# A change to a kernel

A Trainium2 kernel in raw Bass. Each change is traced through the code before it is run; then its result is given, and at the end why.

## The inputs

From the reference program:

~~~python
kernel_name = 'mk_gnn_preln_d1_gnn_r8_f48694'
_drawn_inputs = setup_inputs
def setup_inputs(seed: int=0):
    np.random.seed(seed)
    _w = jnp.asarray
    def _rec_inputs():
        import jax
        import jax.numpy as jnp
        _gk = jax.random.key(seed)
        x = -0.0003713 + 1 * jax.random.normal(jax.random.fold_in(_gk, 1), (12500, 128), jnp.float32)
        src = jax.random.randint(jax.random.fold_in(_gk, 2), (200000,), 0, 12500, jnp.int32)
        dst = jax.random.randint(jax.random.fold_in(_gk, 3), (200000,), 0, 12500, jnp.int32)
        _o = jnp.argsort(dst, stable=True)
        src = src[_o]
        dst = dst[_o]
        edge_attr_48 = -4.21973e-05 + 0.999841 * jax.random.normal(jax.random.fold_in(_gk, 11), (200000, 48), jnp.float32)
        return (x, src, dst, edge_attr_48)
    x, src, dst, edge_attr_48 = _rec_inputs()
    def _L0_gnn_setup():
        import jax, jax.numpy as jnp
        import numpy as np
        N_NODES = 12500
        N_EDGES = 200000
        NODE_DIM = 128
        EDGE_DIM = 48
        HID = 256
        OUT_DIM = 128
        IN_DIM = NODE_DIM + EDGE_DIM
        key = jax.random.key(seed)
        ks = jax.random.split(key, 10)
        def glorot(k, fan_in, fan_out):
            s = (6.0 / (fan_in + fan_out)) ** 0.5
            return jax.random.uniform(k, (fan_in, fan_out), jnp.float32, -s, s)
        return {'x': jax.random.normal(ks[0], (N_NODES, NODE_DIM), jnp.float32), 'edge_attr': jax.random.normal(ks[1], (N_EDGES, EDGE_DIM), jnp.float32), 'edge_index': jax.random.randint(ks[2], (2, N_EDGES), 0, N_NODES, jnp.int64), 'W1': glorot(ks[3], IN_DIM, HID), 'b1': jnp.zeros((HID,), jnp.float32), 'W2': glorot(ks[4], HID, HID), 'b2': jnp.zeros((HID,), jnp.float32), 'W3': glorot(ks[5], HID, OUT_DIM), 'b3': jnp.zeros((OUT_DIM,), jnp.float32)}
    _L0_gnn_all = _L0_gnn_setup()
    _L0_gnn_in = {k: v for k, v in _L0_gnn_all.items() if k in ('W1', 'b1', 'W2', 'b2', 'W3', 'b3')}
    del _L0_gnn_all
    return {'x': x, 'src': src, 'dst': dst, 'edge_attr_48': edge_attr_48, 'L0_gnn_W1': _L0_gnn_in['W1'], 'L0_gnn_b1': _L0_gnn_in['b1'], 'L0_gnn_W2': _L0_gnn_in['W2'], 'L0_gnn_b2': _L0_gnn_in['b2'], 'L0_gnn_W3': _L0_gnn_in['W3'], 'L0_gnn_b3': _L0_gnn_in['b3']}
def setup_inputs(seed=0):
    import zlib
    import numpy as np
    out = dict(_drawn_inputs(seed))
    spreads = {'L0_gnn_b1': (0.0, 0.273), 'L0_gnn_b2': (0.0, 0.1), 'L0_gnn_b3': (0.0, 0.1)}
    factors = {}
    for name, (base, spread) in spreads.items():
        noise = np.random.default_rng([zlib.crc32(name.encode()), seed]).standard_normal(out[name].shape)
        drawn = base * np.exp(spread * noise) if base else spread * noise
        out[name] = jnp.asarray(drawn.astype(out[name].dtype))
    for name, factor in factors.items():
        out[name] = (out[name] * factor).astype(out[name].dtype)
    return out
~~~

## The kernel

This version passes the check below. Parts that the changes do not touch are left out, as marked.

~~~python
from contextlib import ExitStack
import concourse.bass as bass
from concourse import mybir
ALU = mybir.AluOpType
ACT = mybir.ActivationFunctionType
AX = mybir.AxisListType
F32 = mybir.dt.float32
F32R = mybir.dt.float32r
I32 = mybir.dt.int32
def gnn_kernel(nc, x, dst, edge_attr, W1, b1, W2, b2, W3, b3, out):
    N, D = x.shape
    E, ED = edge_attr.shape
    HID = W1.shape[1]
    P = 128
    M = HID // P
    EPS = 1e-5
    PER = 4
    GROUP = P * PER
    NG = -(-E // GROUP)
    TAIL_P = (E - (NG - 1) * GROUP) // PER
    NPG = GROUP * N // E
    GPT = 14
    HALF = GPT // 2
    TILE = NPG * GPT
    TP = TILE // PER
    NT = -(-N // TILE)
    LAST_P = (N - (NT - 1) * TILE) // PER
    BANK = 512
    OVER = BANK - TILE
    WINDOW = 42
    REACH = (WINDOW - 1) / 2
    EARLY = 3
    SLACK = EARLY * NPG
    ROWS = 4
    FULL_ROWS = NG // P
    LAST_G = NG - FULL_ROWS * P
    FAR = float(1 << 20)
    ROW2 = 64
    MAGIC = 1.5 * 2.0 ** 23
# ... lines 40 to 45 stand in the diff
        n = min(HALF, NG - g0)
        return n, min(n, NG - 1 - g0)
    def nodes_p(t):
        return LAST_P if isinstance(t, int) and t == NT - 1 else TP
    with ExitStack() as ctx:
        def sb(name, shape, dt=F32):
            return ctx.enter_context(nc.sbuf_tensor(name, shape, dt))
        def ps(name, shape, dt=F32):
            return ctx.enter_context(nc.psum_tensor(name, shape, dt))
        def sem(name):
            return ctx.enter_context(nc.semaphore(name))
        w1x_hi = sb("w1x_hi", [D, HID], F32R)
        w1x_lo = sb("w1x_lo", [D, HID], F32R)
        w1e_hi = sb("w1e_hi", [ROW2 + ED, HID], F32R)
        w1e_lo = sb("w1e_lo", [ROW2 + ED, HID], F32R)
        w2_hi = sb("w2_hi", [P, M, HID], F32R)
        w2_lo = sb("w2_lo", [P, M, HID], F32R)
        w3 = sb("w3", [P, M, D])
# ... lines 64 to 68 left out
        ident = sb("ident", [P, P])
        one = sb("one", [P, 1])
        window_i = sb("window_i", [P, WINDOW], I32)
        window = sb("window", [P, WINDOW])
        minus_half = sb("minus_half", [P, PER])
        dst_rows = sb("dst_rows", [P, ROWS, GROUP], I32)
# ... lines 75 to 84 stand in the diff
        raw = sb("raw", [P, 4, HALF, PER, ED])
# ... lines 86 to 92 stand in the diff
        stats = sb("stats", [P, PER, 6])
        meanvar = sb("meanvar", [P, 2, PER, 2])
        vareps = sb("vareps", [P, PER])
        rstd = sb("rstd", [P, 2, PER])
        nmr = sb("nmr", [P, 2, PER])
        xn = sb("xn", [P, 2, PER, D])
        resid = sb("resid", [P, 2, PER, D])
# ... lines 100 to 102 left out
        agg_hilo = sb("agg_hilo", [ROW2 + ED, TILE], F32R)
# ... lines 104 to 107 left out
        ones = resid[:, 1, 0, :]
        out_t = sb("out_t", [P, 2, PER, D])
        load_w = out_t[:, :, :, :].rearrange("p k q d -> p (k q d)")
        w2_in = load_w[:, 0:M * HID].rearrange("p (m n) -> p m n", m=M)
        w1x_in = load_w[:, M * HID:(M + 1) * HID]
# ... lines 113 to 121 stand in the diff
        tp = ps("tp", [P, BANK])
# ... lines 123 to 133 stand in the diff
        s_relrow = sem("rel_rows_ready")
        s_relT = sem("rel_transposed")
        s_rel = sem("rel_ready")
# ... lines 137 to 142 left out
        s_carry0 = sem("carry_zeroed")
        s_carry0_act = sem("carry_zeroed_by_act")
        s_edges = [sem(f"edges_loaded{k}") for k in range(4)]
        s_onehot = sem("onehot_ready")
        s_summed = sem("half_summed")
        s_closed = sem("bank_closed")
        s_clear = sem("bank_clear")
        s_agg = sem("agg_ready")
        s_agg_hi = sem("agg_hi_ready")
        s_agg_lo = sem("agg_lo_ready")
        s_w_hi = sem("weights_hi_ready")
        s_w_lo = sem("weights_lo_ready")
        s_carried = sem("overhang_carried")
        s_x = [sem(f"x_loaded{k}") for k in range(2)]
        s_stats = sem("stats_ready")
        s_mv = sem("meanvar_ready")
        s_eps = sem("vareps_ready")
        s_rstd = sem("rstd_ready")
        s_nmr = sem("minus_mean_rstd_ready")
        s_plain = sem("resid_without_b3")
        s_xn = sem("xn_ready")
# ... lines 164 to 177 left out
        def wait(eng, s, count):
            if isinstance(count, int) and count <= 0:
# ... lines 180 to 186 stand in the diff
                    step(i + u, u)
            for i in range(LOOP_END, STEPS):
                step(i, i % 2)
        def where_invalid(eng, engine_type, body):
            eng.wait_ge(s_off, 1)
            _, (flag,) = nc.values_load_multi_w_load_instructions(
                any_invalid[0:1, 0:1], engines=[engine_type], min_val=0, max_val=NG,
                skip_runtime_bounds_check_because="it counts groups")
            with eng.If(flag):
                body()
        def has(i, lag, count):
            return not isinstance(i, int) or 0 <= i - lag < count
        def slot_turn(i, parity):
            return (i - parity) // 2 + 1
# ... lines 201 to 215 stand in the diff
                wait(sp, s_summed, 2 * (i - 2) + half + 1)
                e0 = (i * GPT + half * HALF) * GROUP
                sp.dma_start(raw[:, slot, 0:full].rearrange("p g j d -> p g (j d)"),
                             edge_attr[bass.ds(e0, full * GROUP), :].rearrange(
                                 "(g p j) d -> p g (j d)", p=P, j=PER)).then_inc(s_edges[slot], 16)
                if full < n:
                    sp.dma_start(raw[0:TAIL_P, slot, full].rearrange("p j d -> p (j d)"),
                                 edge_attr[E - TAIL_P * PER:E, :].rearrange(
                                     "(p j) d -> p (j d)", j=PER)).then_inc(s_edges[slot], 16)
            def load_x(t, parity):
                wait(sp, s_plain, t - 1)
                np_ = nodes_p(t)
                of = x[bass.ds(t * TILE, np_ * PER), :].rearrange("(q p) d -> p q d", q=PER)
                for a, b in ([(0, TP)] if np_ == TP else [(0, 96), (96, np_)]):
                    sp.dma_start(x_t[a:b, parity], of[a:b]).then_inc(s_x[parity], 16)
            def store(t, parity):
                sp.wait_ge(s_out, t + 1)
                np_ = nodes_p(t)
# ... lines 234 to 254 stand in the diff
                                 edge_attr[bass.ds(gr * GROUP, rows * PER), :].rearrange(
                                     "(p j) d -> p (j d)", j=PER)).then_inc(s_gen_raw, 16)
                load(0, P)
                with sp.Fori(1, NG - 1) as gr:
                    sp.wait_ge(s_gen_sum, gr * NT)
                    load(gr, P)
                sp.wait_ge(s_gen_sum, (NG - 1) * NT)
                load(NG - 1, TAIL_P)
            where_invalid(sp, mybir.EngineType.SP, general_loads)
# ... lines 264 to 270 stand in the diff
                if has(i, 2, NT):
                    store(i - 2, parity)
# ... lines 273 to 333 stand in the diff
                act.wait_ge(s_nmr, i + 1)
                wait(act, s_tp, i - 1)
                wait(act, s_plain, i - 1)
                for q in range(PER):
                    ln = act.activation(xn[0:np_, parity, q, :], x_t[0:np_, parity, q, :], ACT.Identity,
                                        bias=nmr[0:np_, parity, q:q + 1], scale=rstd[0:np_, parity, q:q + 1])
                ln.then_inc(s_xn, 1)
# ... lines 341 to 357 left out
            def activate1(t):
                n = PER * nodes_p(t)
                for m in range(M):
                    act.wait_ge(s_z1, M * t + m + 1)
                    wait(act, s_h1_lo, M * (t - 1) + m + 1)
# ... lines 363 to 365 left out
                    wait(act, s_z2, M * t)
                    act.activation(h1_hi[:, m, 0:n], h1[:, m, 0:n], ACT.Copy).then_inc(s_h1_hi, 1)
# ... lines 368 to 373 stand in the diff
                if has(i, 1, NT):
                    split_agg(i - 1)
                if has(i, 0, NT):
                    normalize(i, parity)
                if has(i, 2, NT):
# ... lines 379 to 384 stand in the diff
            links = [0]
            def link(*together):
                links[0] += len(together)
# ... lines 388 to 425 stand in the diff
                wait(dve, s_eps, i)
                wait(dve, s_nmr, i - 1)
                for q in range(PER):
                    st = dve.bn_stats(stats[0:np_, q, :], x_t[0:np_, parity, q, :])
                st.then_inc(s_stats, 1)
            def aggregate_stats(i, parity):
                np_ = nodes_p(i)
                for q in range(PER):
                    mv = dve.bn_aggr(meanvar[0:np_, parity, q, :], stats[0:np_, q, :])
                mv.then_inc(s_mv, 1)
                dve.wait_ge(s_mv, i + 1)
                wait(dve, s_rstd, i)
                dve.tensor_scalar(vareps[0:np_, :], meanvar[0:np_, parity, :, 1], EPS, None,
                                  ALU.add).then_inc(s_eps, 1)
            def shift_of_norm(i, parity):
                np_ = nodes_p(i)
                dve.wait_ge(s_rstd, i + 1)
                wait(dve, s_xn, i - 1)
                dve.scalar_tensor_tensor(nmr[0:np_, parity], meanvar[0:np_, parity, :, 0], -1.0,
                                         rstd[0:np_, parity], ALU.mult, ALU.mult).then_inc(s_nmr, 1)
            def onehot_of(i, parity, half):
                n, _ = groups_of(i, half)
                slot = 2 * parity + half
                cols = rel[:, :, :].rearrange("p g j -> p (g j)")[
                    :, bass.ds((i * GPT + half * HALF) * PER, n * PER)]
                return dve.tensor_tensor(onehot[:, slot, 0:n * PER, :],
                                         window[:, :].unsqueeze(1).broadcast_to([P, n * PER, WINDOW]),
                                         cols.unsqueeze(2).broadcast_to([P, n * PER, WINDOW]), ALU.is_equal)
# ... lines 454 to 479 stand in the diff
                def step_of(ins):
                    chain[0] += 1
                    ins.then_inc(s_gen_chain, 1)
                    dve.wait_ge(s_gen_chain, chain[0])
                def turn(rounds, into, shift, sign):
# ... lines 485 to 488 left out
                    dve.wait_ge(s_gen_relT, ROWS * (rounds + 1))
# ... lines 490 to 493 left out
                    step_of(ins)
                dve.wait_ge(s_relT, ROWS)
# ... lines 496 to 509 stand in the diff
                        "p g j -> p (g j)")).then_inc(s_gen_chain, 1)
                    with dve.Fori(0, NT) as n:
                        dve.wait_ge(s_gen_chain, gr * (2 * NT + 1) + 2 * n + 1 + before)
# ... lines 513 to 568 left out
            def add_b3(t, parity):
                np_ = nodes_p(t)
                dve.wait_ge(s_plain, t + 1)
                if isinstance(t, int) and t == 0:
                    dve.wait_ge(s_const, CONSTS)
                dve.tensor_tensor(resid[0:np_, parity], resid[0:np_, parity],
                                  b3r[0:np_, :].unsqueeze(1).broadcast_to([np_, PER, D]),
                                  ALU.add).then_inc(s_resid, 1)
            def finish(t, parity):
                np_ = nodes_p(t)
                dve.wait_ge(s_z3, t + 1)
                dve.wait_ge(s_resid, t + 1)
# ... lines 581 to 594 stand in the diff
                if has(i, 0, NT):
                    load_stats(i, parity)
                if has(i, 1, NT):
                    carry_over(i - 1, 1 - parity)
                if has(i, 0, NT):
                    dve.wait_ge(s_stats, i + 1)
# ... lines 601 to 604 left out
                if has(i, 1, NT):
                    relu_lo(i - 1)
# ... lines 607 to 614 stand in the diff
                    add_x(i - 1, 1 - parity)
# ... lines 616 to 618 left out
                if has(i, 2, NT):
                    finish(i - 2, parity)
# ... lines 621 to 644 stand in the diff
                        pe.wait_ge(s_gen_rows, ROWS * rounds + c + 1)
# ... lines 646 to 650 left out
                def group(gr, rows):
                    with pe.Fori(0, NT) as n:
                        pe.wait_ge(s_gen_raw, (gr + 1) * 16)
                        pe.wait_ge(s_gen_onehot, gr * NT + n + 1)
                        for j in range(PER):
                            mm = pe.matmul(z3[0:ED, :, :].rearrange("p q d -> p (q d)")[:, 0:TILE],
                                           gen_raw[0:rows, j, :], gen_onehot[0:rows, j, :],
                                           start=(j == 0), stop=(j == PER - 1))
                        mm.then_inc(s_gen_sum, 1)
# ... lines 660 to 662 left out
            def offsets_of(i):
                count = sum(groups_of(i, half)[0] for half in range(2))
                _, offsets = nc.values_load_multi_w_load_instructions(
                    offset_row[0:1, bass.ds(i * GPT, count)], engines=[mybir.EngineType.PE],
# ... lines 667 to 675 stand in the diff
                sum_groups(i, parity, 0, offsets[0:HALF])
                sum_groups(i, parity, 1, offsets[HALF:])
            def sum_groups(i, parity, half, offsets):
                n, full = groups_of(i, half)
                slot = 2 * parity + half
                pe.wait_ge(s_edges[slot], 16 * slot_turn(i, parity) + (16 if full < n else 0))
                pe.wait_ge(s_onehot, 2 * i + half + 1)
                for k in range(n):
                    group = half * HALF + k
                    rows = P if k < full else TAIL_P
                    if group == GPT - EARLY and has(i, -1, NT):
                        pe.wait_ge(s_clear, i + 2)
                    for j in range(PER):
                        mm = pe.matmul(banks[0:ED, bass.ds(offsets[k], WINDOW)],
                                       raw[0:rows, slot, k, j, :], onehot[0:rows, slot, k * PER + j, :],
                                       start=False, stop=True, skip_group_check=True)
                    if group == EARLY - 1 and has(i, 1, NT):
                        mm.then_inc(s_closed, 1)
                mm.then_inc(s_summed, 1)
            def transposes(t, parity):
                np_ = nodes_p(t)
                pe.wait_ge(s_xn, t + 1)
                wait(pe, s_hT_lo, t)
                for q in range(PER):
                    tr = pe.transpose(tp[:, q * np_:(q + 1) * np_], xn[0:np_, parity, q, :],
                                      ident[0:np_, 0:np_])
                tr.then_inc(s_tp, 1)
            def layer1(t):
                n = PER * nodes_p(t)
                pe.wait_ge(s_hT_lo, t + 1)
                wait(pe, s_h1, M * t)
# ... lines 707 to 712 stand in the diff
                    pe.matmul(z1[:, m, 0:n], w1x_hi[:, cols], hT_hi[:, 0:n], start=True, stop=False)
                    pe.matmul(z1[:, m, 0:n], w1x_lo[:, cols], hT_hi[:, 0:n], start=False, stop=False)
# ... lines 715 to 746 left out
            def step(i, parity):
                if has(i, 1, NT):
                    layer1(i - 1)
                if has(i, -1, NT):
                    offsets = offsets_of(i + 1)
# ... lines 752 to 755 left out
                if has(i, -1, NT):
# ... lines 757 to 763 stand in the diff
    import numpy as _np
# ... lines 765 to 777 left out
~~~

## The check

Each version is built for the chip and then run in the instruction-level simulator with its race detector on. The run must end, and the outputs must be finite and agree with the reference within bounds. A version can fail by a data race, a semaphore race, a deadlock, NaN or inf, wrong values, a read of memory that it has not written, or a refusal by the build. The simulator fills memory that was never written with NaN and refuses most reads of bytes that still belong to an earlier tile.

## Change 1, to the kernel above

~~~diff
--- before.py
+++ after.py
@@ -40,6 +40,7 @@
     assert N * GROUP == NPG * E and E % PER == 0 and N % PER == 0
     assert WINDOW <= OVER and FULL_ROWS == ROWS - 1
     LOOP_FIRST, LOOP_END = 4, 24
+    WARM0, WARM1, WARM2 = 10, 6, 4
     STEPS = NT + 2
     def groups_of(i, half):
         g0 = i * GPT + half * HALF if isinstance(i, int) else 0
@@ -75,10 +76,12 @@
         rel_rows = sb("rel_rows", [P, ROWS, GROUP])
         farthest = sb("farthest", [P, ROWS])
         centre_i = sb("centre_i", [P, ROWS], I32)
+        first_i = sb("first_i", [P, ROWS], I32)
         g = {n: sb("g_" + n, [P, ROWS]) for n in (
-            "base", "middle", "centre", "drift", "ok1", "ok2", "ok3", "valid", "invalid",
-            "tile", "tilet", "tile_half", "pair", "parity", "offset", "offset2", "offset3",
-            "at_centre", "instead", "placed", "shift")}
+            "base", "middle", "minus_middle", "centre", "tilet", "tile", "tile_half", "pair", "parity",
+            "begin", "in_tile", "at_centre", "other", "if_before", "if_behind", "from_centre",
+            "drift", "place", "before", "behind", "moved1", "moved2", "moved3", "ok1", "ok2", "ok3",
+            "valid", "invalid", "far", "chosen", "placed", "shift")}
         rel = sb("rel", [P, NG, PER])
         offset_row = sb("offset_row", [1, ROWS * P], I32)
         any_invalid = sb("any_invalid", [1, 1], I32)
@@ -86,7 +89,7 @@
         onehot = sb("onehot", [P, 4, HALF * PER, WINDOW])
         agg_carry = sb("agg_carry", [ED, NT * TILE + OVER])
         POOL_ZEROS = 5 * TILE
-        ACT_ZEROS = (POOL_ZEROS, 16 * TILE, 22 * TILE, NT * TILE + OVER)
+        ACT_ZEROS = (POOL_ZEROS, 10 * TILE, 15 * TILE, 21 * TILE, NT * TILE + OVER)
         gen_onehot = onehot[:, 2:4].rearrange("p s e w -> p (s e w)")[:, 0:PER * TILE].rearrange(
             "p (j n) -> p j n", j=PER)
         x_t = sb("x_t", [P, 2, PER, D])
@@ -113,9 +116,8 @@
         w1e_in = load_w[0:ROW2 + ED, (M + 1) * HID:(M + 2) * HID]
         gen_rel = h[:, :, :].rearrange("p m n -> p (m n)")[:, 0:NG * PER].rearrange(
             "p (g j) -> p g j", j=PER)
-        tables = xn[:, :, :, :].rearrange("p k q d -> p (k q d)")
-        tile_cols = tables[:, 0:TILE]
-        tile_i = tables[:, TILE:2 * TILE].bitcast(I32)
+        tile_cols = xn[:, 1].rearrange("p q d -> p (q d)")[:, 0:TILE]
+        tile_i = resid[:, 1].rearrange("p q d -> p (q d)")[:, 0:TILE].bitcast(I32)
         gen_raw = resid[:, 0].rearrange("p q d -> p (q d)")[:, 0:PER * ED].rearrange("p (j d) -> p j d", j=PER)
         gen_cols = sb("gen_cols", [P, PER])
         agg_ps = ps("agg_ps", [P, 2, BANK])
@@ -123,11 +125,19 @@
         z1 = ps("z1", [P, M, BANK])
         z2 = ps("z2", [P, M, BANK])
         z3 = ps("z3", [P, PER, D])
-        row_banks = (z1[:, 0, :], z1[:, 1, :], z3[:, :, :].rearrange("p q d -> p (q d)"), tp[:, :])
+        row_banks = (z1[:, 0, :], z1[:, 1, :], z2[:, 0, :], z2[:, 1, :])
+        invalid_sum = z2[0:1, 1, 500:502]
+        s_weights = sem("weights_loaded")
         s_const = sem("const_loaded")
+        s_first = sem("first_dst_loaded")
+        s_dst0 = sem("first_dst_rows_loaded")
         s_dst = sem("dst_loaded")
         s_pool_const = sem("pool_const")
+        s_pool_zero = sem("pool_zero")
         s_idx = sem("index_step")
+        s_small0 = sem("first_offsets_placed")
+        s_small0T = sem("first_offsets_transposed")
+        s_off0 = sem("first_offsets_ready")
         s_small = sem("small_ready")
         s_smallT = sem("small_transposed")
         s_off = sem("offsets_ready")
@@ -180,7 +190,7 @@
                 return
             eng.wait_ge(s, count)
         def pipeline(eng, step):
-            for i in range(LOOP_FIRST):
+            for i in range(1, LOOP_FIRST):
                 step(i, i % 2)
             with eng.Fori(LOOP_FIRST, LOOP_END, 2) as i:
                 for u in range(2):
@@ -201,15 +211,9 @@
         @block.sync
         def _(sp):
             rows = dst[0:FULL_ROWS * P * GROUP].rearrange("(c r e) -> r c e", r=P, e=GROUP)
-            sp.dma_start(dst_rows[:, 0:FULL_ROWS, :], rows).then_inc(s_dst, 16)
             d0 = FULL_ROWS * P * GROUP
-            sp.dma_start(dst_rows[0:LAST_G - 1, FULL_ROWS, :],
-                         dst[d0:d0 + (LAST_G - 1) * GROUP].rearrange("(r e) -> r e", e=GROUP)).then_inc(s_dst, 16)
             n = TAIL_P * PER
-            sp.dma_start(dst_rows[LAST_G - 1:LAST_G, FULL_ROWS, 0:n],
-                         dst[E - n:E].rearrange("(r e) -> r e", r=1)).then_inc(s_dst, 16)
-            sp.dma_start(dst_rows[LAST_G - 1:LAST_G, FULL_ROWS, n:GROUP],
-                         dst[E - (GROUP - n):E].rearrange("(r e) -> r e", r=1)).then_inc(s_dst, 16)
+            last_rows = dst[d0:d0 + (LAST_G - 1) * GROUP].rearrange("(r e) -> r e", e=GROUP)
             def load_edges(i, parity, half):
                 n, full = groups_of(i, half)
                 slot = 2 * parity + half
@@ -234,21 +238,34 @@
                 to = out[bass.ds(t * TILE, np_ * PER), :].rearrange("(q p) d -> p q d", q=PER)
                 for a, b in ([(0, TP)] if np_ == TP else [(0, 96), (96, np_)]):
                     sp.dma_start(to[a:b], out_t[a:b, parity]).then_inc(s_stored[parity], 16)
-            sp.wait_ge(s_dst, 64)
-            for half in range(2):
-                load_edges(0, 0, half)
+            sp.dma_start(first_i[:, 0:FULL_ROWS], rows[:, :, 0], allow_slow_non_contiguous=True).then_inc(s_first, 16)
+            sp.dma_start(dst_rows[:, 0, :], rows[:, 0, :]).then_inc(s_dst0, 16)
+            sp.dma_start(first_i[0:LAST_G - 1, FULL_ROWS:ROWS], last_rows[:, 0:1],
+                         allow_slow_non_contiguous=True).then_inc(s_first, 16)
+            sp.dma_start(first_i[LAST_G - 1:LAST_G, FULL_ROWS:ROWS],
+                         dst[E - n:E - n + 1].rearrange("(r e) -> r e", r=1)).then_inc(s_first, 16)
+            load_edges(0, 0, 0)
+            sp.dma_start(dst_rows[:, 1:FULL_ROWS, :], rows[:, 1:FULL_ROWS, :]).then_inc(s_dst, 16)
+            sp.dma_start(dst_rows[0:LAST_G - 1, FULL_ROWS, :], last_rows).then_inc(s_dst, 16)
+            sp.dma_start(dst_rows[LAST_G - 1:LAST_G, FULL_ROWS, 0:n],
+                         dst[E - n:E].rearrange("(r e) -> r e", r=1)).then_inc(s_dst, 16)
+            sp.dma_start(dst_rows[LAST_G - 1:LAST_G, FULL_ROWS, n:GROUP],
+                         dst[E - (GROUP - n):E].rearrange("(r e) -> r e", r=1)).then_inc(s_dst, 16)
+            load_edges(0, 0, 1)
             load_x(0, 0)
-            sp.dma_start(w2_in, W2.rearrange("(m p) n -> p m n", p=P)).then_inc(s_const, 16)
-            sp.dma_start(w1x_in, W1[0:D, :]).then_inc(s_const, 16)
+            load_edges(1, 1, 0)
+            sp.dma_start(w2_in, W2.rearrange("(m p) n -> p m n", p=P)).then_inc(s_weights, 16)
+            sp.dma_start(w1x_in, W1[0:D, :]).then_inc(s_weights, 16)
             for a in (0, ROW2):
-                sp.dma_start(w1e_in[a:a + ED, :], W1[D:D + ED, :]).then_inc(s_const, 16)
-            sp.dma_start(w3[:, :, :], W3.rearrange("(m p) n -> p m n", p=P)).then_inc(s_const, 16)
+                sp.dma_start(w1e_in[a:a + ED, :], W1[D:D + ED, :]).then_inc(s_weights, 16)
+            load_edges(1, 1, 1)
             sp.dma_start(b1c[:, :], b1.rearrange("(m p) -> p m", p=P), allow_slow_non_contiguous=True).then_inc(s_const, 16)
             sp.dma_start(b2c[:, :], b2.rearrange("(m p) -> p m", p=P), allow_slow_non_contiguous=True).then_inc(s_const, 16)
             sp.dma_start(b3r[:, :], b3.rearrange("(r n) -> r n", r=1).broadcast_to([P, D])).then_inc(s_const, 16)
+            sp.dma_start(w3[:, :, :], W3.rearrange("(m p) n -> p m n", p=P)).then_inc(s_const, 16)
+            load_x(1, 1)
             for half in range(2):
-                load_edges(1, 1, half)
-            load_x(1, 1)
+                load_edges(2, 0, half)
             def general_loads():
                 def load(gr, rows):
                     sp.dma_start(gen_raw[0:rows].rearrange("p j d -> p (j d)"),
@@ -264,7 +281,7 @@
             def step(i, parity):
                 if has(i, -2, NT):
                     load_edges(i + 2, parity, 0)
-                if has(i, -1, NT) and not (isinstance(i, int) and i == 0):
+                if has(i, -1, NT):
                     load_x(i + 1, 1 - parity)
                 if has(i, -2, NT):
                     load_edges(i + 2, parity, 1)
@@ -273,61 +290,71 @@
             pipeline(sp, step)
             sp.wait_ge(s_stored[0], 16 * (NT // 2))
             sp.wait_ge(s_stored[1], 16 * (NT // 2 + 1))
-        CONSTS = 16 * 8
+        WEIGHTS, CONSTS = 16 * 4, 16 * 4
         @block.gpsimd
         def _(pool):
-            pool.memset(ones, 1.0).then_inc(s_pool_const, 1)
             pool.iota(window_i[:, :], pattern=[[1, WINDOW]], base=0, channel_multiplier=0).then_inc(s_pool_const, 1)
             pool.iota(centre_i[:, :], pattern=[[NPG * P, ROWS]], base=0,
                       channel_multiplier=NPG).then_inc(s_pool_const, 1)
-            pool.iota(tile_i[:, :], pattern=[[1, TILE]], base=0, channel_multiplier=0).then_inc(s_pool_const, 1)
-            pool.memset(minus_half[:, :], -0.5).then_inc(s_pool_const, 1)
-            pool.memset(one[:, :], 1.0).then_inc(s_pool_const, 1)
-            pool.memset(agg_hilo[:, :].bitcast(F32), 0.0).then_inc(s_pool_const, 1)
-            pool.memset(w1e_hi[:, :].bitcast(F32), 0.0).then_inc(s_pool_const, 1)
-            pool.memset(w1e_lo[:, :].bitcast(F32), 0.0).then_inc(s_pool_const, 1)
             pool.memset(zeros[:, :], 0.0).then_inc(s_pool_const, 1)
-            pool.wait_ge(s_pool_const, 10)
+            pool.memset(ones, 1.0).then_inc(s_pool_const, 1)
+            pool.wait_ge(s_pool_const, 4)
             pool.affine_select(out=ident[:, :], in_=ones, compare_op=ALU.is_equal, fill=0.0, base=0,
                                pattern=[[-1, P]], channel_multiplier=1).then_inc(s_pool_const, 1)
+            pool.memset(one[:, :], 1.0).then_inc(s_pool_const, 1)
+            pool.memset(minus_half[:, :], -0.5).then_inc(s_pool_const, 1)
+            pool.wait_ge(s_pool_const, 5)
+            pool.wait_ge(s_small0, 1)
+            pool.memset(agg_hilo[:, :].bitcast(F32), 0.0).then_inc(s_pool_zero, 1)
+            pool.memset(w1e_hi[:, :].bitcast(F32), 0.0).then_inc(s_pool_zero, 1)
+            pool.memset(w1e_lo[:, :].bitcast(F32), 0.0).then_inc(s_pool_zero, 1)
+            pool.iota(tile_i[:, :], pattern=[[1, TILE]], base=0, channel_multiplier=0).then_inc(s_pool_zero, 1)
             pool.memset(agg_carry[:, 0:POOL_ZEROS], 0.0).then_inc(s_carry0, 1)
+            def rstd_of(i, parity):
+                np_ = nodes_p(i)
+                pool.wait_ge(s_eps, i + 1)
+                wait(pool, s_xn, i - 1)
+                wait(pool, s_nmr, i - 1)
+                pool.tensor_tensor(rstd[0:np_, parity], vareps[0:np_, :], minus_half[0:np_, :],
+                                   ALU.pow).then_inc(s_rstd, 1)
             def step(i, parity):
                 if has(i, 0, NT):
-                    np_ = nodes_p(i)
-                    pool.wait_ge(s_eps, i + 1)
-                    wait(pool, s_xn, i - 1)
-                    wait(pool, s_nmr, i - 1)
-                    pool.tensor_tensor(rstd[0:np_, parity], vareps[0:np_, :], minus_half[0:np_, :],
-                                       ALU.pow).then_inc(s_rstd, 1)
+                    rstd_of(i, parity)
+            pool.wait_ge(s_pool_const, 7)
+            rstd_of(0, 0)
             pipeline(pool, step)
         @block.scalar
         def _(act):
             def clear_bank(k):
                 act.activation(agg_ps[0:ED, k, :], zeros[0:ED, :].broadcast_to([ED, BANK]),
                                ACT.Copy).then_inc(s_clear, 1)
-            act.wait_ge(s_pool_const, 10)
+            act.wait_ge(s_pool_const, 3)
             act.activation(silu_try[:, :], zeros[:, :], ACT.Silu)
             def clear_carry(k):
                 a, b = ACT_ZEROS[k:k + 2]
                 act.activation(agg_carry[:, a:b], zeros[0:ED, :].broadcast_to([ED, b - a]),
                                ACT.Copy).then_inc(s_carry0_act, 1)
-            for k in range(2):
-                clear_bank(k)
-            clear_carry(0)
-            for c in range(ROWS):
+            def rel_of(c):
                 n = P if c < FULL_ROWS else LAST_G
                 act.wait_ge(s_relT, c + 1)
                 act.activation(rel[:, c * P:c * P + n, :],
                                row_banks[c].rearrange("p (j r) -> p r j", j=PER)[:, 0:n, :],
                                ACT.Copy).then_inc(s_rel, 1)
+            for k in range(2):
+                clear_bank(k)
+            clear_carry(0)
+            rel_of(0)
             clear_carry(1)
-            act.wait_ge(s_const, CONSTS)
+            clear_carry(2)
+            for c in range(1, ROWS):
+                rel_of(c)
+            act.wait_ge(s_weights, WEIGHTS)
             act.activation(w2_hi[:, :, :].rearrange("p m n -> p (m n)"), w2_in.rearrange("p m n -> p (m n)"),
                            ACT.Copy).then_inc(s_w_hi, 1)
             act.activation(w1x_hi[:, :], w1x_in, ACT.Copy).then_inc(s_w_hi, 1)
+            act.wait_ge(s_pool_zero, 3)
             for a in (0, ROW2):
                 act.activation(w1e_hi[a:a + ED, :], w1e_in[a:a + ED, :], ACT.Copy).then_inc(s_w_hi, 1)
-            clear_carry(2)
             def normalize(i, parity):
                 np_ = nodes_p(i)
                 act.wait_ge(s_x[parity], 16 * slot_turn(i, parity) + (16 if np_ != TP else 0))
@@ -368,6 +395,8 @@
             def step(i, parity):
                 if has(i, 1, NT):
                     relu(i - 1)
+                if isinstance(i, int) and i == 1:
+                    clear_carry(3)
                 if has(i, 1, NT - 2):
                     act.wait_ge(s_carried, i)
                     clear_bank(1 - parity)
@@ -379,6 +408,7 @@
                     activate2(i - 2)
                 if has(i, 1, NT):
                     activate1(i - 1)
+            normalize(0, 0)
             pipeline(act, step)
         @block.vector
         def _(dve):
@@ -388,38 +418,59 @@
                 for ins in together:
                     ins.then_inc(s_idx, 1)
                 dve.wait_ge(s_idx, links[0])
-            to_tile = (
-                lambda node: dve.tensor_scalar(g["tilet"][:, :], node[:, :], 0.5 - TILE / 2, 1.0 / TILE,
-                                               ALU.add, ALU.mult),
-                lambda: dve.tensor_scalar(g["tile"][:, :], g["tilet"][:, :], MAGIC, -MAGIC, ALU.add, ALU.add),
-                lambda: dve.tensor_scalar(g["tile_half"][:, :], g["tile"][:, :], 0.5, -0.25, ALU.mult, ALU.add),
-                lambda: dve.tensor_scalar(g["pair"][:, :], g["tile_half"][:, :], MAGIC, -MAGIC, ALU.add, ALU.add),
-                lambda: dve.scalar_tensor_tensor(g["parity"][:, :], g["pair"][:, :], -2.0, g["tile"][:, :],
-                                                 ALU.mult, ALU.add),
-                lambda node: dve.scalar_tensor_tensor(g["offset"][:, :], g["tile"][:, :], -float(TILE), node[:, :],
-                                                      ALU.mult, ALU.add),
-                lambda: dve.scalar_tensor_tensor(g["offset2"][:, :], g["parity"][:, :], float(BANK), g["offset"][:, :],
-                                                 ALU.mult, ALU.add))
-            link(*[dve.memset(tile[:, :], 0) for tile in (g["base"], g["middle"], farthest)])
-            dve.wait_ge(s_pool_const, 11)
+            link(*[dve.memset(tile[:, :], 0) for tile in (g["base"], farthest)])
+            dve.wait_ge(s_pool_const, 2)
             link(dve.tensor_scalar(window[:, :], window_i[:, :], -REACH, None, ALU.add),
                  dve.tensor_copy(g["centre"][:, :], centre_i[:, :]))
-            for step_of_tile in to_tile:
-                link(step_of_tile(g["centre"]) if step_of_tile in (to_tile[0], to_tile[5]) else step_of_tile())
-            link(dve.tensor_copy(g["at_centre"][:, :], g["offset2"][:, :]))
-            dve.wait_ge(s_dst, 64)
+            link(dve.tensor_scalar(g["tilet"][:, :], g["centre"][:, :], 0.5 - TILE / 2, 1.0 / TILE,
+                                   ALU.add, ALU.mult))
+            link(dve.tensor_scalar(g["tile"][:, :], g["tilet"][:, :], MAGIC, -MAGIC, ALU.add, ALU.add))
+            link(dve.tensor_scalar(g["tile_half"][:, :], g["tile"][:, :], 0.5, -0.25, ALU.mult, ALU.add),
+                 dve.tensor_scalar(g["begin"][:, :], g["tile"][:, :], float(TILE), None, ALU.mult))
+            link(dve.tensor_scalar(g["pair"][:, :], g["tile_half"][:, :], MAGIC, -MAGIC, ALU.add, ALU.add),
+                 dve.tensor_tensor(g["in_tile"][:, :], g["centre"][:, :], g["begin"][:, :], ALU.subtract))
+            link(dve.scalar_tensor_tensor(g["parity"][:, :], g["pair"][:, :], -2.0, g["tile"][:, :],
+                                          ALU.mult, ALU.add))
+            link(dve.tensor_scalar(g["if_before"][:, :], g["parity"][:, :], -2.0 * BANK, float(BANK + TILE),
+                                   ALU.mult, ALU.add),
+                 dve.tensor_scalar(g["if_behind"][:, :], g["parity"][:, :], -2.0 * BANK, float(BANK - TILE),
+                                   ALU.mult, ALU.add),
+                 dve.scalar_tensor_tensor(g["at_centre"][:, :], g["parity"][:, :], float(BANK), g["in_tile"][:, :],
+                                          ALU.mult, ALU.add))
             row_sets = ((P, slice(0, FULL_ROWS)), (LAST_G, slice(FULL_ROWS, ROWS)))
-            link(*[dve.tensor_copy(g["base"][0:r, c], dst_rows[0:r, c, 0]) for r, c in row_sets])
-            link(dve.tensor_scalar(g["middle"][:, :], g["base"][:, :], REACH, None, ALU.add))
-            for c in range(ROWS):
+            dve.wait_ge(s_first, 48)
+            link(*[dve.tensor_copy(g["base"][0:r, c], first_i[0:r, c]) for r, c in row_sets])
+            link(dve.tensor_scalar(g["middle"][:, :], g["base"][:, :], REACH, None, ALU.add),
+                 dve.tensor_tensor(g["drift"][:, :], g["base"][:, :], g["centre"][:, :], ALU.subtract),
+                 dve.tensor_tensor(g["place"][:, :], g["base"][:, :], g["begin"][:, :], ALU.subtract))
+            def rows_of(c):
                 r = P if c < FULL_ROWS else LAST_G
                 dve.tensor_scalar(rel_rows[0:r, c, :], dst_rows[0:r, c, :], g["middle"][0:r, c:c + 1], None,
                                   ALU.subtract).then_inc(s_relrow, 1)
-            dve.wait_ge(s_relrow, ROWS)
-            for r, c in row_sets:
-                last = dve.tensor_reduce(farthest[0:r, c], rel_rows[0:r, c, :], AX.X, ALU.max,
+            def reduce_of(r, c):
+                return dve.tensor_reduce(farthest[0:r, c], rel_rows[0:r, c, :], AX.X, ALU.max,
                                          apply_absolute_value=True)
-            link(last)
+            dve.wait_ge(s_dst0, 16)
+            link(dve.tensor_scalar(rel_rows[:, 0, :], dst_rows[:, 0, :], g["middle"][:, 0:1], None, ALU.subtract),
+                 dve.scalar_tensor_tensor(g["before"][:, :], g["place"][:, :], 0.0, g["if_before"][:, :],
+                                          ALU.is_lt, ALU.mult),
+                 dve.scalar_tensor_tensor(g["behind"][:, :], g["place"][:, :], float(TILE), g["if_behind"][:, :],
+                                          ALU.is_ge, ALU.mult),
+                 dve.tensor_scalar(g["ok1"][:, :], g["drift"][:, :], -float(SLACK), None, ALU.is_ge))
+            link(reduce_of(P, slice(0, 1)),
+                 dve.tensor_tensor(g["moved2"][:, :], g["drift"][:, :], g["before"][:, :], ALU.add),
+                 dve.scalar_tensor_tensor(g["ok2"][:, :], g["drift"][:, :], float(SLACK), g["ok1"][:, :],
+                                          ALU.is_le, ALU.mult))
+            link(dve.tensor_tensor(g["moved3"][:, :], g["moved2"][:, :], g["behind"][:, :], ALU.add),
+                 dve.scalar_tensor_tensor(g["ok3"][:, :], g["base"][:, :], 0.0, g["ok2"][:, :],
+                                          ALU.is_ge, ALU.mult))
+            link(dve.scalar_tensor_tensor(g["valid"][:, 0:1], farthest[:, 0:1], REACH, g["ok3"][:, 0:1],
+                                          ALU.is_le, ALU.mult))
+            dve.scalar_tensor_tensor(g["placed"][:, 0:1], g["moved3"][:, 0:1], g["valid"][:, 0:1],
+                                     g["at_centre"][:, 0:1], ALU.mult, ALU.add).then_inc(s_small0, 1)
+            link(dve.tensor_scalar(g["far"][:, 0:1], g["valid"][:, 0:1], -FAR, FAR, ALU.mult, ALU.add))
+            dve.tensor_scalar(rel_rows[:, 0, :], rel_rows[:, 0, :], g["far"][:, 0:1], None,
+                              ALU.add).then_inc(s_relrow, 1)
             def load_stats(i, parity):
                 np_ = nodes_p(i)
                 dve.wait_ge(s_x[parity], 16 * slot_turn(i, parity) + (16 if np_ != TP else 0))
@@ -454,26 +505,41 @@
             def make_onehot(i, parity, half):
                 wait(dve, s_summed, 2 * (i - 2) + half + 1)
                 onehot_of(i, parity, half).then_inc(s_onehot, 1)
-            link(dve.tensor_tensor(g["drift"][:, :], g["base"][:, :], g["centre"][:, :], ALU.subtract), to_tile[0](g["base"]))
-            link(dve.tensor_scalar(g["ok1"][:, :], g["drift"][:, :], -float(SLACK), None, ALU.is_ge), to_tile[1]())
-            link(dve.scalar_tensor_tensor(g["ok2"][:, :], g["drift"][:, :], float(SLACK), g["ok1"][:, :],
-                                          ALU.is_le, ALU.mult), to_tile[2]())
-            link(dve.scalar_tensor_tensor(g["ok3"][:, :], g["base"][:, :], 0.0, g["ok2"][:, :],
-                                          ALU.is_ge, ALU.mult), to_tile[3]())
-            link(dve.scalar_tensor_tensor(g["valid"][:, :], farthest[:, :], REACH, g["ok3"][:, :],
-                                          ALU.is_le, ALU.mult), to_tile[4]())
-            link(to_tile[5](g["base"]))
-            link(dve.tensor_scalar(g["invalid"][:, :], g["valid"][:, :], -1.0, 1.0, ALU.mult, ALU.add),
-                 to_tile[6]())
-            link(dve.tensor_tensor(g["instead"][:, :], g["invalid"][:, :], g["at_centre"][:, :], ALU.mult),
-                 dve.tensor_tensor(g["offset3"][:, :], g["offset2"][:, :], g["valid"][:, :], ALU.mult))
-            dve.tensor_tensor(g["placed"][:, :], g["offset3"][:, :], g["instead"][:, :], ALU.add).then_inc(s_small, 1)
+            def weights_lo():
+                dve.wait_ge(s_w_hi, 4)
+                dve.wait_ge(s_pool_zero, 4)
+                for lo, whole, hi in (
+                        (w2_lo[:, :, :].rearrange("p m n -> p (m n)"), w2_in.rearrange("p m n -> p (m n)"),
+                         w2_hi[:, :, :].rearrange("p m n -> p (m n)")),
+                        (w1x_lo[:, :], w1x_in, w1x_hi[:, :]),
+                        (w1e_lo[0:ED, :], w1e_in[0:ED, :], w1e_hi[0:ED, :])):
+                    dve.tensor_tensor(lo, whole, hi.bitcast(F32), ALU.subtract).then_inc(s_w_lo, 1)
+            dve.wait_ge(s_small0T, 1)
+            dve.tensor_copy(offset_row[:, 0:P], z3[0:1, 0, :]).then_inc(s_off0, 1)
             dve.wait_ge(s_rel, 1)
             make_onehot(0, 0, 0)
+            make_onehot(0, 0, 1)
+            dve.wait_ge(s_dst, 64)
+            for c in range(1, ROWS):
+                rows_of(c)
+            make_onehot(1, 1, 0)
+            load_stats(0, 0)
+            dve.wait_ge(s_stats, 1)
+            aggregate_stats(0, 0)
+            make_onehot(1, 1, 1)
+            dve.wait_ge(s_relrow, ROWS)
+            link(reduce_of(P, slice(1, FULL_ROWS)), reduce_of(LAST_G, slice(FULL_ROWS, ROWS)))
+            shift_of_norm(0, 0)
+            link(dve.scalar_tensor_tensor(g["valid"][:, 1:ROWS], farthest[:, 1:ROWS], REACH, g["ok3"][:, 1:ROWS],
+                                          ALU.is_le, ALU.mult))
+            link(dve.tensor_tensor(g["chosen"][:, 1:ROWS], g["moved3"][:, 1:ROWS], g["valid"][:, 1:ROWS], ALU.mult),
+                 dve.tensor_scalar(g["invalid"][:, :], g["valid"][:, :], -1.0, 1.0, ALU.mult, ALU.add))
+            dve.tensor_tensor(g["placed"][:, 1:ROWS], g["chosen"][:, 1:ROWS], g["at_centre"][:, 1:ROWS],
+                              ALU.add).then_inc(s_small, 1)
+            weights_lo()
             dve.wait_ge(s_smallT, 1)
-            dve.tensor_copy(offset_row[:, :], z3[0:1, :, :].rearrange("p q d -> p (q d)"))
-            dve.tensor_reduce(any_invalid[:, :], tp[0:1, 0:2], AX.X, ALU.max).then_inc(s_off, 1)
-            make_onehot(0, 0, 1)
+            dve.tensor_copy(offset_row[:, P:], z3[0:1, 1:ROWS, :].rearrange("p q d -> p (q d)"))
+            dve.tensor_reduce(any_invalid[:, :], invalid_sum, AX.X, ALU.max).then_inc(s_off, 1)
             dve.wait_ge(s_rel, ROWS)
             def general_path():
                 chain = [0]
@@ -496,14 +562,14 @@
                 step_of(dve.tensor_scalar(g["ok1"][:, :], g["valid"][:, :], FAR, None, ALU.mult))
                 step_of(dve.scalar_tensor_tensor(g["shift"][:, :], g["invalid"][:, :], FAR, g["middle"][:, :],
                                                  ALU.mult, ALU.add))
+                dve.wait_ge(s_pool_zero, 4)
                 step_of(dve.tensor_copy(tile_cols, tile_i))
                 dve.wait_ge(s_carry0, 1)
                 dve.wait_ge(s_carry0_act, len(ACT_ZEROS) - 1)
                 turn(0, gen_rel, g["ok1"], ALU.add)
-                dve.wait_ge(s_onehot, 2)
+                dve.wait_ge(s_onehot, 4)
                 turn(1, rel, g["shift"], ALU.subtract)
-                for half in range(2):
-                    step_of(onehot_of(0, 0, half))
+                dve.wait_ge(s_summed, 4)
                 before = chain[0]
                 def group(gr):
                     dve.tensor_copy(gen_cols[:, :], gen_rel[:, bass.ds(gr, 1), :].rearrange(
@@ -581,14 +647,6 @@
                 wait(dve, s_stored[parity], 16 * (slot_turn(t, parity) - 1))
                 dve.tensor_tensor(out_t[0:np_, parity], z3[0:np_, :, :], resid[0:np_, parity],
                                   ALU.add).then_inc(s_out, 1)
-            def weights_lo():
-                dve.wait_ge(s_w_hi, 4)
-                for lo, whole, hi in (
-                        (w2_lo[:, :, :].rearrange("p m n -> p (m n)"), w2_in.rearrange("p m n -> p (m n)"),
-                         w2_hi[:, :, :].rearrange("p m n -> p (m n)")),
-                        (w1x_lo[:, :], w1x_in, w1x_hi[:, :]),
-                        (w1e_lo[0:ED, :], w1e_in[0:ED, :], w1e_hi[0:ED, :])):
-                    dve.tensor_tensor(lo, whole, hi.bitcast(F32), ALU.subtract).then_inc(s_w_lo, 1)
             def step(i, parity):
                 if has(i, 2, NT):
                     h1_lo_part(i - 2, 0)
@@ -607,8 +665,6 @@
                     agg_lo(i - 1)
                 if has(i, 0, NT):
                     shift_of_norm(i, parity)
-                if isinstance(i, int) and i == 0:
-                    weights_lo()
                 if has(i, -1, NT):
                     make_onehot(i + 1, 1 - parity, 0)
                 if has(i, 1, NT):
@@ -621,24 +677,27 @@
             pipeline(dve, step)
         @block.tensor
         def _(pe):
-            pe.wait_ge(s_pool_const, 11)
+            pe.wait_ge(s_pool_const, 6)
             n_groups = [P] * FULL_ROWS + [LAST_G]
-            for c, r in enumerate(n_groups):
+            def turn_rows(c):
+                r = n_groups[c]
                 pe.wait_ge(s_relrow, c + 1)
                 for j in range(PER):
                     tr = pe.transpose(row_banks[c][:, j * P:j * P + r],
                                       rel_rows[0:r, c, :].rearrange("r (p j) -> r j p", j=PER)[:, j, :],
                                       ident[0:r, 0:r])
                 tr.then_inc(s_relT, 1)
-            pe.wait_ge(s_small, 1)
-            pe.wait_ge(s_rel, ROWS)
-            for c in range(ROWS):
-                pe.matmul(z3[0:1, c, :], g["placed"][:, c:c + 1], ident[:, :], start=True, stop=True)
-            for c in range(FULL_ROWS):
-                pe.matmul(tp[0:1, 0:1], g["invalid"][:, c:c + 1], one[:, :],
-                          start=(c == 0), stop=(c == FULL_ROWS - 1))
-            pe.matmul(tp[0:1, 1:2], g["invalid"][0:LAST_G, FULL_ROWS:ROWS], one[0:LAST_G, :],
-                      start=True, stop=True, skip_group_check=True).then_inc(s_smallT, 1)
+            for _ in range(WARM0):
+                pe.matmul(tp[:, 0:P], ident[:, :], ident[:, :], start=True, stop=True)
+            pe.wait_ge(s_small0, 1)
+            pe.matmul(z3[0:1, 0, :], g["placed"][:, 0:1], ident[:, :], start=True, stop=True).then_inc(s_small0T, 1)
+            turn_rows(0)
+            for k in range(WARM1):
+                pe.matmul(tp[0:ED, 0:WINDOW], ident[:, 0:ED], ident[:, 0:WINDOW], start=True, stop=True)
+                pe.matmul(tp[ROW2:ROW2 + ED, 0:WINDOW], ident[:, 0:ED], ident[:, 0:WINDOW], start=True, stop=True,
+                          tile_position=(0, ROW2))
+            for k in range(WARM2):
+                pe.matmul(tp[:, 0:P], ident[:, :], ident[:, :], start=True, stop=True)
             def general_path():
                 for rounds in range(2):
                     for c, r in enumerate(n_groups):
@@ -667,9 +726,6 @@
                     min_val=0, max_val=2 * BANK - WINDOW,
                     skip_runtime_bounds_check_because="valid groups lie within SLACK of their tile")
                 return offsets
-            pe.wait_ge(s_off, 1)
-            first_offsets = offsets_of(0)
-            where_invalid(pe, mybir.EngineType.PE, general_path)
             banks = agg_ps[:, :, :].rearrange("p k n -> p (k n)")
             pe.wait_ge(s_clear, 2)
             def sum_tile(i, parity, offsets):
@@ -707,6 +763,7 @@
                 if isinstance(t, int) and t == 0:
                     pe.wait_ge(s_w_lo, 3)
                     pe.wait_ge(s_w_hi, 4)
+                    pe.wait_ge(s_weights, WEIGHTS)
                     pe.wait_ge(s_const, CONSTS)
                 for m in range(M):
                     cols = slice(m * P, (m + 1) * P)
@@ -757,7 +814,24 @@
                     sum_tile(i + 1, 1 - parity, offsets)
                 if has(i, 1, NT):
                     layer2(i - 1)
-            sum_tile(0, 0, first_offsets)
+            pe.wait_ge(s_off0, 1)
+            offsets = offsets_of(0)
+            sum_tile(0, 0, offsets)
+            offsets = offsets_of(1)
+            for c in range(1, ROWS):
+                turn_rows(c)
+            sum_tile(1, 1, offsets)
+            transposes(0, 0)
+            pe.wait_ge(s_small, 1)
+            for c in range(1, ROWS):
+                pe.matmul(z3[0:1, c, :], g["placed"][:, c:c + 1], ident[:, :], start=True, stop=True)
+            pe.wait_ge(s_rel, ROWS)
+            for c in range(FULL_ROWS):
+                pe.matmul(invalid_sum[:, 0:1], g["invalid"][:, c:c + 1], one[:, :],
+                          start=(c == 0), stop=(c == FULL_ROWS - 1))
+            pe.matmul(invalid_sum[:, 1:2], g["invalid"][0:LAST_G, FULL_ROWS:ROWS], one[0:LAST_G, :],
+                      start=True, stop=True, skip_group_check=True).then_inc(s_smallT, 1)
+            where_invalid(pe, mybir.EngineType.PE, general_path)
             pipeline(pe, step)
 _INS = ["x", "dst", "edge_attr_48", "L0_gnn_W1", "L0_gnn_b1", "L0_gnn_W2", "L0_gnn_b2", "L0_gnn_W3", "L0_gnn_b3"]
 def kernel(**inputs):
~~~

### Trace

1. Hunks in order.
 - 40: three WARM constants; `pipeline` starts at step 1.
 - 75–86: `first_i`; new `g` names; `ACT_ZEROS` gains a fourth Act range.
 - 113–123: `tile_cols` to `xn[:,1]`, `tile_i` to `resid[:,1]`; row banks are z1[0], z1[1], z2[0], z2[1]; `invalid_sum` in z2; semaphores `s_weights`, `s_first`, `s_dst0`, `s_pool_zero`, `s_small0`, `s_small0T`, `s_off0`.
 - SP: DMAs reordered; step 0's loads moved to the prologue.
 - Pool: constants reordered and split over two semaphores; `rstd_of(0, 0)` in the prologue.
 - Act: `clear_carry` calls moved, the last one into step 1; `normalize(0, 0)` in the prologue.
 - DVE: new offset arithmetic; row 0 goes first; four one-hots, the stats of tile 0 and `weights_lo` in the prologue.
 - PE: warm-up matmuls; `sum_tile(0)`, `sum_tile(1)` and `transposes(0)` come before the `s_smallT` matmuls and the general path.

2. Sizes: NG = 391, NPG = 32, TILE = 448, NT = 28, TAIL_P = 80, LAST_G = 7, GPT = 14, HALF = 7, EARLY = 3, SLACK = 96, BANK = 512.

3. Is every byte of `first_i` that is read also written? The three DMAs fill [128, 0:3], rows 0–5 of column 3, and row 6 from `dst[E - n]` = dst[199680] = dst[390·512]. `dve.wait_ge(s_first, 48)` equals 3·16, and the copies take `0:r` rows only. `g["base"]` is memset first, so rows 7–127 of column 3 hold 0.

4. Do the new offsets match the old ones? With the base one tile earlier, the offset relative to the centre must change by TILE + (1 − 2·parity)·BANK. `if_before` is −2·BANK·parity + BANK + TILE, which is equal. `if_behind` has −TILE, also right. `place < 0` and `place >= TILE` select them. `moved3` = drift + before + behind, and `placed` adds `at_centre`. Every read on DVE of an earlier result of this offset arithmetic follows a `link` wait.

5. `s_dst` now carries four DMAs (rows 1–2, last rows, two tail pieces), which makes 64, and DVE waits 64. `s_dst0` covers row 0. `s_weights` has four DMAs (w2, w1x, w1e twice) against 64. `s_const` has b1, b2, b3 and w3, again 64. All four counts agree.

6. Pool counts: window 1, centre 2, zeros 3, ones 4, ident 5, one 6, minus_half 7. DVE waits 2, Act waits 3 (zeros), PE waits 6 (ident and one), and Pool waits 7 before `rstd_of`. `tile_i` overlays `ones`, and `pool.wait_ge(s_pool_const, 5)` makes the `affine_select` finish first. `s_pool_zero` reaches 3 before Act writes `w1e_hi` and 4 before DVE writes `w1e_lo`.

7. Could a PSUM bank be hit by two engines? `invalid_sum` lies in z2 bank 1, which `rel_of(3)` reads. `pe.wait_ge(s_rel, ROWS)` precedes the matmuls into it. PE writes z3 columns 1–3 after `s_off0`, which DVE raises with its read of z3 column 0. `where_invalid` makes PE wait for `s_off` before later work reuses z2 or z3. The warm matmuls write only `tp`. These accesses are separated.

8. Can the first two tiles' sums run where they now stand? `pe.wait_ge(s_off0, 1)` needs DVE's copy from z3. That copy needs `s_small0T`, which follows `s_small0`. PE's `sum_tile(0, 0, offsets)` then needs one-hots 1 and 2, which need `s_rel` 1, supplied by `turn_rows(0)` and `rel_of(0)`. At group 11 of tile 0 the wait is `pe.wait_ge(s_clear, i + 2)` = 2, met by Act's two initial clears. Tile 0 finishes and `s_summed` is 2.

9. PE next transposes rows 1–3 and enters `sum_tile(1, 1, offsets)`. One-hots 3 and 4 are produced by DVE before it waits on `s_smallT`. At group 2, `has(1, 1, NT)` holds, so `s_closed` becomes 1. In half 1, k = 4 gives group 11 = GPT − EARLY, and `has(1, -1, NT)` tests 0 <= 2 < 28, which is true. PE therefore waits for `s_clear >= 3`.

10. Who gives the third clear? `clear_bank` is called for k in range(2) in Act's prologue, then only in Act's `step`, under `if has(i, 1, NT - 2): act.wait_ge(s_carried, i)`. For i = 1 that is a wait for `s_carried` 1 before bank 0 is cleared. Act's step 1 also has `relu(0)` in front; its own waits are left out and are not needed here.

11. Who gives `s_carried` 1? The name is "overhang_carried", and its work is `carry_over(i - 1, ...)`, called in DVE's `step(1)`. The body of `carry_over` is left out, but every printed call is in DVE's pipeline. Before the pipeline, DVE's queue holds `weights_lo()`, then `dve.wait_ge(s_smallT, 1)`, the `offset_row` copy, `any_invalid`, and `dve.wait_ge(s_rel, ROWS)`. `carry_over(0)` thus cannot issue until `s_smallT` is 1.

12. Who gives `s_smallT`? Its only printed increment is on PE's last `invalid_sum` matmul, after `sum_tile(1, 1, offsets)`, `transposes(0, 0)` and `pe.wait_ge(s_small, 1)`. The Trainium skill's tensor-engine page says matmuls start and complete in program order and that only LDWEIGHTS is pulled ahead, so PE cannot jump past the group 11 wait. The cycle is:
 - PE waits for `s_clear` 3;
 - Act waits for `s_carried` 1;
 - DVE waits for `s_smallT` 1;
 - PE must first leave tile 1.

13. Was the order different before? PE waited for `s_off` and raised `s_smallT` ahead of all sums, and tile 1's sum was in step 0, when DVE was free to reach step 1. The move created the cycle. An early release could only come from hidden code raising `s_carried` or `s_clear` ahead of DVE's `s_smallT` wait, or `s_smallT` ahead of tile 1's sum. DVE's left-out lines all stand behind that wait, those inside `general_path`'s `turn` after `s_off` in execution, so the printed lines offer none.

14. Remaining places. `clear_carry(3)` in step 1 feeds a DVE wait for four in the general path, which these inputs should not take: drift of the sorted indices is about 14 nodes of standard deviation against 96. SP's edge loads for tile 2 wait only for `s_summed` 1 and 2, both reached. The warm matmul at `tile_position=(0, ROW2)` writes PSUM partitions from 64, matching its column tile.

15. The cycle does not depend on timing: tile 1 always reaches group 11, and no printed line lets Act or DVE go first. It comes before any output is stored. The forecast is that the run stops with PE, Act and DVE waiting on each other.

Verdict before the run: it deadlocks (chance of passing: 4 in 100).

### Result

The version deadlocked.

~~~text
DeadlockException: Deadlock detected!
simulate(): machine quiescent with 12 timeline(s) still parked — deadlock:
  Core 0: PE waits for ACT, ACT waits for PE.
  The program has branches, so an instruction said to be still to come may never run.
  Core 0: PE is stuck at I-3658 (FusedRegOps, just before kernel.py:745): bank_clear (Sem132) is 2 and must be >= 3. ACT I-360 (Activation, kernel.py:329) would add 1, but comes 2 instructions after I-357, where ACT is stuck; 7 more instructions would add to it.
  Core 0: ACT is stuck at I-357 (Activation, kernel.py:372): transposed (Sem149) is 0 and must be >= 1. PE I-1800 (Matmult, kernel.py:756) would add 1, but comes 18 instructions after I-3658, where PE is stuck; 9 more instructions would add to it.
  Core 0: DVE is stuck at I-807 (TensorCopy, kernel.py:541): small_transposed (Sem112) is 0 and must be >
~~~

## Trying a fix

PE is parked in `sum_tile(1, 1, offsets)` at group 11, with `bank_clear` at 2 of 3. Act, which owes the third clear, is parked on `transposed` at 0 of 1, likely in `relu(0)`; step 10 set that wait aside. PE's `transposes(0, 0)` would supply it, but stands behind the sum. DVE waits for `small_transposed`, also behind the sum: the second cycle, of step 12. The message is cut in DVE's line. The change moved tile 1's sum ahead of both suppliers. A repair must put it behind both, and its group 11 behind `where_invalid`: a taken general path would otherwise repeat the slip, since its `s_gen_relT` waits precede DVE's pipeline, as does its `s_summed` wait for 4. That wait becomes 2, with `gen_onehot` in tile 0's spent slots, so tile 1's one-hots survive.

~~~diff
--- before.py
+++ after.py
@@ -91,5 +91,5 @@
         POOL_ZEROS = 5 * TILE
         ACT_ZEROS = (POOL_ZEROS, 10 * TILE, 15 * TILE, 21 * TILE, NT * TILE + OVER)
-        gen_onehot = onehot[:, 2:4].rearrange("p s e w -> p (s e w)")[:, 0:PER * TILE].rearrange(
+        gen_onehot = onehot[:, 0:2].rearrange("p s e w -> p (s e w)")[:, 0:PER * TILE].rearrange(
             "p (j n) -> p j n", j=PER)
         x_t = sb("x_t", [P, 2, PER, D])
@@ -570,5 +570,5 @@
                 dve.wait_ge(s_onehot, 4)
                 turn(1, rel, g["shift"], ALU.subtract)
-                dve.wait_ge(s_summed, 4)
+                dve.wait_ge(s_summed, 2)
                 before = chain[0]
                 def group(gr):
@@ -818,8 +818,6 @@
             offsets = offsets_of(0)
             sum_tile(0, 0, offsets)
-            offsets = offsets_of(1)
             for c in range(1, ROWS):
                 turn_rows(c)
-            sum_tile(1, 1, offsets)
             transposes(0, 0)
             pe.wait_ge(s_small, 1)
@@ -833,4 +831,6 @@
                       start=True, stop=True, skip_group_check=True).then_inc(s_smallT, 1)
             where_invalid(pe, mybir.EngineType.PE, general_path)
+            offsets = offsets_of(1)
+            sum_tile(1, 1, offsets)
             pipeline(pe, step)
 _INS = ["x", "dst", "edge_attr_48", "L0_gnn_W1", "L0_gnn_b1", "L0_gnn_W2", "L0_gnn_b2", "L0_gnn_W3", "L0_gnn_b3"]
~~~

PE now raises `s_tp` and `s_smallT` before tile 1's sum, so Act passes its wait and DVE reaches `carry_over(0)`. Group 2 of that sum raises `s_closed` before group 11 needs the third clear. Slots 0 and 1 hold 2352 elements against the 1792 of `gen_onehot`. Every prologue count still matches. The left-out waits on the carry ranges and on reused buffers could hide a second fault, since the deadlock stopped the run early; passing is still the likelier outcome. Chance of passing: 77 in 100.

The patched version passed the check.

The pass shows that neither cycle holds on the path that these inputs take. The patch adds more order than needed: that a repair "must put it behind both" is false of groups 0–10, since group 11 alone waits for `s_clear`. Their place ahead of the `s_smallT` matmuls is given up. The slot and `s_summed` hunks are unproven: sorted inputs should not take the general path, and DVE's call to it is a left-out line. The patched version was not run on a chip.

## Why change 1 failed

The deciding rule comes from the code and the tensor-engine page: matmuls start and complete in program order, so a wait inside moved work also holds the matmuls behind it. Before the change, tile 1's sum stood in step 0, behind the offset matmuls and, likely, behind tile 0's transposes, whose call is left out. A chip would hang as well, since the waits are unconditional; not run.

The trace in hindsight. The trace's forecast was right on the deadlock. Step 9 and the program order on PE in step 12 decided it: the `s_clear` 3 wait stands ahead of what its supplier needs.

Step 10 is false where it sets `relu(0)` aside: "its own waits are left out and are not needed here". The message puts ACT at "transposed", two instructions before the clear. So step 12's "Act waits for `s_carried` 1" is false for where ACT stopped. Step 15's "PE, Act and DVE waiting on each other" misses too: the reported pair is PE and ACT, and DVE waits behind PE.

The cycle through DVE is still likely in the printed order, resting on the left-out `carry_over`. The result settles step 13's doubt: no hidden line released the wait. Step 14 named one wait of the general path and passed over another, the wait for `s_summed` 4, which would meet the same obstacle; by its printed waits the patched version removes that obstacle too, but the run does not test it.

To carry over. When work moves earlier in an engine's queue, as here from a pipelined step into a prologue, list each semaphore wait inside it and follow each supplier's queue back; here that queue needed increments which the same engine issues only after the moved work.
